# A change to a kernel

A Trainium2 kernel in Tile for eight cores. Each change is traced through the code before it is run; then its result is given, and at the end why.

## The reference

~~~python
import numpy as np
import jax
import jax.numpy as jnp
def _softmax(x, axis=-1):
    return jax.nn.softmax(x, axis=axis)
def _gelu(x):
    return jax.nn.gelu(x, approximate=True)
def _silu(x):
    return jax.nn.silu(x)
def _sigmoid(x):
    return jax.nn.sigmoid(x)
def _layernorm(x, axis=-1, eps=1e-05):
    m = jnp.mean(x, axis=axis, keepdims=True)
    v = jnp.var(x, axis=axis, keepdims=True)
    return (x - m) / jnp.sqrt(v + eps)
def _scatter_add(tgt, idx, src, axis=0):
    return tgt.at[idx].add(src)
def _segment_sum(src, seg, n):
    return jax.ops.segment_sum(src, seg, n)
kernel_name = 'mk_rec_standalone_d1_rec_r8_cd14e1'
def setup_float32(seed: int=0):
    np.random.seed(seed)
    _w = jnp.asarray
    def _rec_inputs():
        import jax
        import jax.numpy as jnp
        _rk = jax.random.key(0)
        r_F = -7.10856e-05 + 0.999911 * jax.random.normal(jax.random.fold_in(_rk, 1), (2048, 64, 128), jnp.float32)
        return r_F
    r_F = _rec_inputs()
    def _L0_rec_setup():
        import jax, jax.numpy as jnp
        import numpy as np
        B, NF, D = (1024, 64, 128)
        key = jax.random.key(0)
        k1, k2, k3, k4 = jax.random.split(key, 4)
        F = jax.random.normal(k1, (B, NF, D), dtype=jnp.float32)
        W = jax.random.normal(k2, (NF, NF, D), dtype=jnp.float32) * 0.05
        K_w = jax.random.normal(k3, (D, D), dtype=jnp.float32) * (1.0 / np.sqrt(D))
        Q_w = jax.random.normal(k4, (D, D), dtype=jnp.float32) * (1.0 / np.sqrt(D))
        return {'F': F, 'W': W, 'K_w': K_w, 'Q_w': Q_w}
    _L0_rec_all = _L0_rec_setup()
    _L0_rec_in = {k: v for k, v in _L0_rec_all.items() if k in ('W', 'K_w', 'Q_w')}
    del _L0_rec_all
    return {'r_F': r_F, 'L0_rec_W': _L0_rec_in['W'], 'L0_rec_K_w': _L0_rec_in['K_w'], 'L0_rec_Q_w': _L0_rec_in['Q_w']}
def reference_float32(r_F, L0_rec_W, L0_rec_K_w, L0_rec_Q_w):
    import jax
    import jax.numpy as jnp
    def _L0_rec_ref(F, W, K_w, Q_w):
        import jax, jax.numpy as jnp
        import numpy as np
        B, NF, D = (1024, 64, 128)
        Kf = jnp.einsum('bjd,ed->bje', F, K_w)
        S = jnp.einsum('bid,bjd->bij', F, Kf)
        out = jnp.einsum('bij,ijd->bid', S, W)
        out = out + jnp.einsum('bid,ed->bie', F, Q_w)
        return out
    y = _L0_rec_ref(r_F, L0_rec_W, L0_rec_K_w, L0_rec_Q_w)
    return y
_drawn_inputs = setup_float32
def setup_float32(seed=0):
    import zlib
    import numpy as np
    out = dict(_drawn_inputs(seed))
    spreads = {}
    factors = {}
    for name, (base, spread) in spreads.items():
        noise = np.random.default_rng([zlib.crc32(name.encode()), seed]).standard_normal(out[name].shape)
        drawn = base * np.exp(spread * noise) if base else spread * noise
        out[name] = jnp.asarray(drawn.astype(out[name].dtype))
    for name, factor in factors.items():
        out[name] = (out[name] * factor).astype(out[name].dtype)
    return out
def setup_inputs():
    return {k: jnp.asarray(v).astype(jnp.bfloat16) for k, v in setup_float32(0).items()}
def reference(**inputs):
    out = reference_float32(**{k: v.astype(jnp.float32) for k, v in inputs.items()})
    return jax.tree.map(lambda v: v.astype(jnp.bfloat16), out)
~~~

## The kernel

This version passes the check below.

~~~python
import contextlib
import numpy as np
from concourse import mybir
import concourse.bass as bass
from concourse.kernels.custom_comms.operand import get_peer_info
from concourse.libnrt import PhysicalAddress
from concourse.replica_groups import logical_to_physical_core_id
from concourse.masks import make_identity
BF = mybir.dt.bfloat16
F32 = mybir.dt.float32
ET = mybir.EngineType
NF, D = 64, 128
ROUNDS = [16] + [32] * 8 + [16]
NE = 3
NR = len(ROUNDS)
EARLY = sum(ROUNDS[:NE])
RU = 6
FBUFS = 2
FIRST = [(0, 0, 0), (0, 0, 1), (0, 2, 0), (0, 0, 4), (0, 1, 1), (0, 1, 4), (0, 2, 1),
         (0, 3, 0), (0, 2, 4), (0, 3, 1), (0, 3, 4), (1, 0, 0), (1, 1, 0),
         (1, 0, 1), (1, 2, 0), (1, 0, 4), (1, 1, 1), (1, 1, 4), (1, 2, 1), (2, 0, 0), (1, 2, 4)]
UNITS = [(r, slice(t, t + 8)) for r, nb in enumerate(ROUNDS) for t in range(0, nb // 2, 8)]
def ranks(r):
    return range(8) if r < NE else range(4, 8) if r == NR - 1 else range(1, 8)
def groups(u):
    return [(1, 4), (4, 8)] if u % RU < 3 and u < 2 * RU else [(max(1, ranks(UNITS[u][0])[0]), 8)]
def pieces(r, ts):
    cuts = [0, 2, 4, 6, 8] if r == 0 else [0, 2, 4, 8] if r == 1 and ts.start == 0 else [0, 4, 8] if r < 3 or (r, ts.start) == (3, 0) else [0, 8]
    return [slice(ts.start + a, ts.start + b) for a, b in zip(cuts, cuts[1:])]
def input_shard_spec():
    return {}
def diag(ap, step, n):
    l = [list(x) for x in ap.ap]
    return bass.AP(ap.tensor, ap.offset, l[:2] + [[step, n]] + l[2:])
def rank_pa(arm, rank):
    logical = arm.logical - arm.logical % 8 + rank
    phys = logical_to_physical_core_id(logical, arm.node_id_4)
    return PhysicalAddress.from_phys(phys, node_id=arm.node_id_4)
def batch0(rank, r):
    if r < NE:
        return 8 * sum(ROUNDS[:r]) + rank * ROUNDS[r]
    if r == NR - 1:
        return 8 * EARLY + (rank - 4) * ROUNDS[r]
    return 8 * EARLY + 4 * ROUNDS[-1] + 7 * sum(ROUNDS[NE:r]) + (rank - 1) * ROUNDS[r]
def rows(x, b0, nb):
    return x[b0:b0 + nb].rearrange("b (h t) d -> (b h) t d", t=nb // 2)
def kernel(tc, ins, outs):
    nc = tc.nc
    F, W, Kw, Qw = ins["r_F"], ins["L0_rec_W"], ins["L0_rec_K_w"], ins["L0_rec_Q_w"]
    out = outs[0]
    with contextlib.ExitStack() as es:
        E = es.enter_context
        const = E(tc.sbuf_pool(name="const", bufs=1))
        opool = E(tc.sbuf_pool(name="opool", bufs=1))
        work = E(tc.sbuf_pool(name="work", bufs=1))
        loads = E(tc.sbuf_pool(name="loads", bufs=1))
        rpool = E(tc.sbuf_pool(name="rpool", bufs=1))
        psum = E(tc.psum_pool(name="psum", bufs=1))
        osb = [opool.tile([128, nb // 2, D], BF, name=f"o{r}") for r, nb in enumerate(ROUNDS)]
        recv = [rpool.tile([128, 7, 8, D], BF, name=f"recv{k}") for k in range(RU)]
        wt = [const.tile([128, 16, D], BF, name=f"wt{k}") for k in range(2)]
        wsh = [const.tile([128, 2, D], BF, name=f"wsh{k}") for k in range(2)]
        ksb = const.tile([128, D], BF, name="ksb")
        qsb = const.tile([128, D], BF, name="qsb")
        qT = const.tile([128, D], BF, name="qT")
        ident = const.tile([128, 128], BF, name="ident")
        warm = const.tile([128, 512], BF, name="warm")
        scr = const.tile([128, 8], BF, name="scr")
        fts = {}
        def f_tile(r):
            T = ROUNDS[r] // 2
            bufs = 1 if T == 8 else FBUFS
            fts[r] = loads.tile([128, T, D], BF, name=f"f{T}", tag=f"f{T}", bufs=bufs)
        n_first = sum(1 for nb in ROUNDS[:NE] if nb == 16)
        for r in range(NE + 1):
            f_tile(r)
        pid = nc.scalar.partition_id()
        lsem = [tc.alloc_semaphore(f"ld{k}") for k in range(2)]
        def load_f(r):
            f_tile(r)
            n = ROUNDS[r]
            with tc.tile_critical(name=f"load{r}", done={(lsem[r % 2], 16): [fts[r]]}):
                nc.scalar.dma_start(
                    out=fts[r][:], in_=rows(F[bass.ds(pid * n + batch0(0, r), n)], 0, n),
                    cond=(pid != 0), cond_hint=True).then_inc(lsem[r % 2], 16)
        E(tc.manual_schedule())
        NU = len(UNITS)
        NC = NU - RU
        NP = sum(len(groups(u)) * len(pieces(*UNITS[u])) for u in range(RU))
        cc = E(tc.collective(replica_groups=[list(range(8))], shared_outs=[x[:] for x in recv] + [x[:] for x in wt],
                             sems=NP + RU + 3, alternate_barrier_sems=True))
        it = iter(cc.sems)
        rs = [[[next(it) for _ in groups(u)] for _ in pieces(*UNITS[u])] for u in range(RU)]
        for u in range(RU, NU):
            rs.append([rs[u - RU][-1][-len(groups(u)):]])
        cs = [next(it) for _ in range(RU)] * 2
        wsem = [next(it) for _ in range(2)]
        done = next(it)
        nc.gpsimd.dma_start(out=ksb[:], in_=Kw[:, :])
        make_identity(nc, ident[:])
        nc.vector.memset(warm[:], 0.0)
        nc.gpsimd.dma_start(out=qsb[:], in_=Qw[:, :])
        nc.scalar.copy(scr[:], warm[:, 0:8])
        st = {nb: [const.tile([128, 32, 128], BF, name=f"st{nb}_{k}") for k in range(nb // 16)] for nb in (16, 32)}
        nc.vector.memset(st[16][0][:], 0.0)
        nc.gpsimd.memset(st[32][0][:], 0.0)
        def after(x, y):
            tc.add_manual_dep(x.ins, y.ins.name, mybir.DependencyInfo(
                mybir.DependencyClass.Sync, mybir.DependencyReason.DATA))
        for arm in tc.SwitchCoreId([ET.SP], n=128):
            me = arm.logical % 8
            f0, f1 = (rows(F, batch0(me, r), ROUNDS[r]) for r in range(2))
            for h in range(2):
                nc.sync.dma_start(out=fts[0][:, h * 4:h * 4 + 4], in_=f0[:, h * 4:h * 4 + 4])
            for k in range(2):
                for h in range(2):
                    i0 = h * 32 + (me // 2) * 8 + k * 4 + (me % 2) * 2
                    last_shard = nc.sync.dma_start(out=wsh[k][h * 64:h * 64 + 64],
                                                   in_=W[i0:i0 + 2].rearrange("i j d -> j i d"))
                nc.sync.dma_start(out=fts[1][:, k * 8:k * 8 + 8], in_=f1[:, k * 8:k * 8 + 8])
        for k in range(2):
            inc = cc.remote_dma_broadcast_einops(wt[k][:].rearrange("p (r u) d -> p r (u d)", r=8),
                                                 wsh[k][:].rearrange("p u d -> p (u d)"),
                                                 remote_sem=wsem[k], repeat="R p f -> S p R f", local_sem=done)
            cc.wait_inc(wsem[k], inc, acquire=[wt[k][:]])
        nc.gpsimd.memset(st[32][1][:], 0.0)
        def evac(e, o, i):
            return nc.vector.tensor_copy(o, i) if e == 0 else nc.scalar.copy(o, i)
        pw = psum.tile([128, 512], F32, name="pw", tag="o1")
        def filler(n):
            for _ in range(n):
                nc.tensor.matmul(pw[:, 0:128], warm[:, 0:128], warm[:, 0:128], start=True, stop=True)
        ctx, left = {}, {}
        def begin(r):
            nb = ROUNDS[r]
            c = dict(nb=nb, T=nb // 2, nih=128 // nb, A=64 // nb, g={})
            c["ft"] = work.tile([128, nb, 64], BF, name="ft", tag="ft", bufs=3)
            c["ftc"] = c["ft"][:].rearrange("d b i -> d (b i)")
            c["ftf"] = c["ft"][:].rearrange("d b (h t) -> d (b h) t", t=c["T"])
            c["S"] = st[nb][r % len(st[nb])]
            ctx[r] = c
        def TR(r, k, tag=None):
            c = ctx[r]
            if r == 0:
                for h in range(2):
                    p = psum.tile([128, 4, 128], BF, name="pft", tag=f"{('ft', 's')[h]}{k}")
                    for t in range(2):
                        nc.tensor.transpose(p[:, t, :], fts[r][:, k * 4 + h * 2 + t, :], ident[:])
                    t0 = k * 4 + h * 2
                    evac(h, c["ftf"][:, :, t0:t0 + 2].rearrange("d p t -> d t p"), p[:, 0:2])
                return
            p = psum.tile([128, 4, 128], BF, name="pft", tag=tag or f"ft{k % 2}")
            for t in range(4):
                nc.tensor.transpose(p[:, t, :], fts[r][:, k * 4 + t, :], ident[:])
            evac(k % 2, c["ftf"][:, :, k * 4:k * 4 + 4].rearrange("d p t -> d t p"), p[:])
        def G(r, ch, tag=None):
            c = ctx[r]
            c["g"][ch] = g = work.tile([128, 512], BF, name="g", tag=f"g{ch % 2}", bufs=2)
            n = 256 if r == 0 else 512
            for h in range(512 // n):
                pg = psum.tile([128, n], F32, name="pg", tag=f"{('g', 'ft')[ch]}{h}" if r == 0 else tag or f"g{ch % 2}")
                b = ch * 512 + h * n
                nc.tensor.matmul(pg[:], ksb[:], c["ftc"][:, b:b + n], start=True, stop=True)
                evac(ch % 2 if r else h, g[:, h * n:(h + 1) * n], pg[:])
        def SS(r, ch, tag=None):
            c = ctx[r]
            A, T, nih, e, g = c["A"], c["T"], c["nih"], ch % 2, c["g"][ch]
            ps = psum.tile([128, 4, 128], F32, name="ps", tag=tag or f"s{e}")
            for q in range(4):
                b = ch * 512 + q * 128
                nc.tensor.matmul(ps[:, q, :], c["ftc"][:, b:b + 128], g[:, q * 128:q * 128 + 128],
                                 start=(q == 0), stop=(q == 3))
            n = T // (2 if r == 0 else 1)
            for t0 in range(0, T, n):
                for bp in range(2):
                    for ihp in range(2):
                        hs = slice(ihp * 64, ihp * 64 + 64)
                        c0 = bp * 64 + ihp * 32
                        src = ps[bp * 64:bp * 64 + 64, :, c0:c0 + 32].rearrange(
                            "p q (a t) -> p q a t", a=A)[:, :, :, t0:t0 + n]
                        b0 = ch * 8 + bp
                        base = c["S"][hs, t0 * A:(t0 + n) * A:A].rearrange("p t (b h) -> p h b t", h=nih)[
                            :, ihp * A, b0:ch * 8 + 8:2]
                        evac(e, diag(base, 128 + 1, A), src)
        def O(r, k, hs=None):
            c = ctx[r]
            A, T, S = c["A"], c["T"], c["S"]
            n = 2 if r == 0 or (r, k) == (1, 0) else 4
            for h in hs or range(4 // n):
                po = psum.tile([128, n, 128], F32, name="po", tag=f"o{(k + h + (n == 2 and r)) % 2}")
                t0 = k * 4 + h * n
                for t in range(n):
                    for a in range(A):
                        x = a * T + t0 + t
                        nc.tensor.matmul(po[:, t, :], S[:, (t0 + t) * A + a, :],
                                         wt[(x >> 2) & 1][:, (x >> 3) * 4 + (x & 3), :],
                                         start=(t == 0 and a == 0), stop=False)
                for t in range(n):
                    nc.tensor.matmul(po[:, t, :], c["ftf"][:, :, t0 + t], qT[:], start=False, stop=(t == n - 1))
                left[r, k, h] = evac(1 if (r, k) == (0, 1) else (k + h) % 2, osb[r][:, t0:t0 + n, :], po[:])
        def C(r):
            return ROUNDS[r] // 8
        def run(items):
            for x in items:
                x[0](*x[1:])
        def load(r):
            if NE < r < NR:
                load_f(r)
        def load_next(r):
            for arm in tc.SwitchCoreId([ET.SP], n=128):
                me = arm.logical % 8
                if me in ranks(r):
                    src = rows(F, batch0(me, r), ROUNDS[r])
                    n = 8 if me else 16
                    for t in range(0, 16, n):
                        ld = nc.sync.dma_start(out=fts[r][:, t:t + n], in_=src[:, t:t + n])
                        after(ld, left[r - 2, t // 8, 0] if me else last_shard)
        def q_transpose():
            pq = psum.tile([128, 128], BF, name="pq", tag="g0")
            nc.tensor.transpose(pq[:], qsb[:], ident[:])
            nc.vector.tensor_copy(qT[:], pq[:])
        run([(filler, 18), (begin, 0), (TR, 0, 0), (TR, 0, 1), (filler, 6),
             (G, 0, 0), (G, 0, 1), (filler, 4), (SS, 0, 0), (SS, 0, 1),
             (q_transpose,), (filler, 2), (begin, 1), (TR, 1, 0), (TR, 1, 1), (O, 0, 0),
             (TR, 1, 2, "g0"), (TR, 1, 3, "g1"), (O, 0, 1, [0]), (load_next, 2),
             (G, 1, 0, "ft0"), (G, 1, 1, "ft1"), (G, 1, 2), (G, 1, 3),
             (SS, 1, 0), (SS, 1, 1), (O, 0, 1, [1]), (SS, 1, 2, "ft0"), (SS, 1, 3, "ft1"),
             (begin, 2), (TR, 2, 0, "g0"), (TR, 2, 1, "g1"), (O, 1, 0), (TR, 2, 2), (TR, 2, 3), (O, 1, 1), (load_next, 3),
             (G, 2, 0), (G, 2, 1), (O, 1, 2), (SS, 2, 0), (SS, 2, 1), (G, 2, 2), (G, 2, 3), (O, 1, 3),
             (SS, 2, 2), (SS, 2, 3), (load, 4), (begin, 3), (TR, 3, 0), (TR, 3, 1), (O, 2, 0), (TR, 3, 2), (TR, 3, 3),
             (O, 2, 1), (G, 3, 0), (G, 3, 1), (begin, 4), (O, 2, 2), (SS, 3, 0), (SS, 3, 1), (G, 3, 2), (G, 3, 3),
             (TR, 4, 0), (TR, 4, 1), (O, 2, 3), (SS, 3, 2), (SS, 3, 3), (TR, 4, 2), (TR, 4, 3), (load, 5)])
        def has(f, r, k):
            if r < NR and k < C(r):
                f(r, k)
        for r in range(3, NR):
            if r + 2 < NR:
                begin(r + 2)
            O(r, 0)
            has(G, r + 1, 0), has(G, r + 1, 1)
            O(r, 1)
            has(O, r, 2)
            has(SS, r + 1, 0), has(SS, r + 1, 1)
            has(O, r, 3)
            has(G, r + 1, 2), has(G, r + 1, 3)
            has(TR, r + 2, 0), has(TR, r + 2, 1)
            has(SS, r + 1, 2), has(SS, r + 1, 3)
            has(TR, r + 2, 2), has(TR, r + 2, 3)
            load(r + 3)
        SP = nc.sync
        def store(r, q0, q1, buf, ts):
            nb, T, n = ROUNDS[r], ROUNDS[r] // 2, q1 - q0
            b0 = batch0(q0, r)
            dst = out[b0:b0 + n * nb].rearrange("(q b) (h t) d -> q (b h) t d", q=n, t=T)
            dst = dst.rearrange("q p t d -> p q t d")[:, :, ts]
            SP.dma_start(out=dst.rearrange("p q t d -> p q (t d)"), in_=buf.rearrange("p q t d -> p q (t d)"))
        for arm in tc.SwitchCoreId([ET.Pool, ET.SP], n=128):
            me = arm.logical % 8
            if me == 0:
                peers = {q: (rank_pa(arm, q), get_peer_info(arm.pa, rank_pa(arm, q)).peer_dma_mask) for q in range(1, 8)}
                inc = [0] + [bin(get_peer_info(pa, arm.pa).peer_dma_mask).count("1") for pa, _ in peers.values()]
                cc.wait_entry_barrier(synchronizes=[x[:] for x in recv])
                def arrive(u):
                    r, ts = UNITS[u]
                    for k, p in enumerate(pieces(r, ts)):
                        for (q0, q1), sem in zip(groups(u), rs[u][k]):
                            cc.wait_inc(sem, sum(inc[q0:q1]), acquire=[
                                recv[u % RU][:, q0 - 1:q1 - 1, p.start - ts.start:p.stop - ts.start]])
                acks = 0
                for u in range(RU):
                    arrive(u)
                todo = {}
                for u, (r, ts) in enumerate(UNITS):
                    for k, p in enumerate(pieces(r, ts)):
                        for q0, q1 in ([(0, 1)] if r < NE else []) + groups(u):
                            todo[u, k, q0] = (q1, p)
                todo[0, 0, 0] = (1, slice(0, todo.pop((0, 1, 0))[1].stop))
                order = FIRST + [x for x in todo if x not in FIRST]
                for n, (u, k, q0) in enumerate(order):
                    r, ts = UNITS[u]
                    buf = recv[u % RU]
                    q1, p = todo[u, k, q0]
                    step = max(1, 8 // (p.stop - p.start))
                    for q in range(q0, q1, step):
                        e = min(q + step, q1)
                        src = buf[:, q - 1:e - 1, p.start - ts.start:p.stop - ts.start] if q else osb[r][:, p].unsqueeze(1)
                        store(r, q, e, src, p)
                    if u in [x[0] for x in order[n + 1:]]:
                        continue
                    if u < NC:
                        for q in ranks(UNITS[u + RU][0]):
                            if q:
                                pa, m = peers[q]
                                cc.remote_sem_update(cs[u], pid=pa.pnc, routing_id=pa.rid,
                                                     dma_engine_mask=m & -m, release=[buf[:]], local_sem=done)
                                acks += 1
                        arrive(u + RU)
                cc.wait_inc(done, acks + 2 * nc.gpsimd.remote_dma_broadcast_local_sem_inc, block_collective=True)
            else:
                dst = rank_pa(arm, 0)
                m = get_peer_info(arm.pa, dst).peer_dma_mask
                for u, (r, ts) in enumerate(UNITS):
                    if me not in ranks(r):
                        continue
                    if u >= RU:
                        cc.wait_inc(cs[u - RU], 1, block_collective=True)
                    for k, p in enumerate(pieces(r, ts)):
                        sem = rs[u][k][[q0 <= me < q1 for q0, q1 in groups(u)].index(True)]
                        cc.remote_dma(recv[u % RU][:, me - 1, p.start - ts.start:p.stop - ts.start], osb[r][:, p],
                                      remote_sem=sem, pid=dst.pnc, routing_id=dst.rid, dma_engine_mask=m)
                cc.wait_inc(done, 2 * nc.gpsimd.remote_dma_broadcast_local_sem_inc, block_collective=True)
~~~

## The check

Each version is built for the chip and then run in the instruction-level simulator with its race detector on. The run must end, and the outputs must be finite and agree with the reference within bounds. A version can fail by a data race, a semaphore race, a deadlock, NaN or inf, wrong values, a read of memory that it has not written, or a refusal by the build. The simulator fills memory that was never written with NaN and refuses most reads of bytes that still belong to an earlier tile. Tile gives a tile its slot at its first write; tiles of one tag take their slots in the order in which the code first writes them, while other ready work may be reordered; a deadlock over slots is found when the kernel is built.

## Change 1, to the kernel above

~~~diff
--- before.py
+++ after.py
@@ -88,12 +88,12 @@
         NC = NU - RU
         NP = sum(len(groups(u)) * len(pieces(*UNITS[u])) for u in range(RU))
         cc = E(tc.collective(replica_groups=[list(range(8))], shared_outs=[x[:] for x in recv] + [x[:] for x in wt],
-                             sems=NP + RU + 3, alternate_barrier_sems=True))
+                             sems=NP + 4, alternate_barrier_sems=True))
         it = iter(cc.sems)
         rs = [[[next(it) for _ in groups(u)] for _ in pieces(*UNITS[u])] for u in range(RU)]
         for u in range(RU, NU):
             rs.append([rs[u - RU][-1][-len(groups(u)):]])
-        cs = [next(it) for _ in range(RU)] * 2
+        credit = next(it)
         wsem = [next(it) for _ in range(2)]
         done = next(it)
         nc.gpsimd.dma_start(out=ksb[:], in_=Kw[:, :])
@@ -291,7 +291,7 @@
                         for q in ranks(UNITS[u + RU][0]):
                             if q:
                                 pa, m = peers[q]
-                                cc.remote_sem_update(cs[u], pid=pa.pnc, routing_id=pa.rid,
+                                cc.remote_sem_update(credit, pid=pa.pnc, routing_id=pa.rid,
                                                      dma_engine_mask=m & -m, release=[buf[:]], local_sem=done)
                                 acks += 1
                         arrive(u + RU)
@@ -303,7 +303,7 @@
                     if me not in ranks(r):
                         continue
                     if u >= RU:
-                        cc.wait_inc(cs[u - RU], 1, block_collective=True)
+                        cc.wait_inc(credit, 1, block_collective=True)
                     for k, p in enumerate(pieces(r, ts)):
                         sem = rs[u][k][[q0 <= me < q1 for q0, q1 in groups(u)].index(True)]
                         cc.remote_dma(recv[u % RU][:, me - 1, p.start - ts.start:p.stop - ts.start], osb[r][:, p],
~~~

### Trace

1. The diff, hunk by hunk.
- Hunk 1a: the collective's `sems` goes from `NP + RU + 3` to `NP + 4`.
- Hunk 1b: `cs`, a list of six semaphores repeated twice, becomes one `credit`. The iterator now yields `credit`, two `wsem` and `done`.
- Hunk 2: rank 0's `remote_sem_update` for a freed `recv` slot raises `credit` instead of `cs[u]`.
- Hunk 3: a peer about to refill a slot waits on `credit` instead of `cs[u - RU]`.
No tile, bank, tag or shape changes.

2. Does the iterator run dry? `UNITS` has 1 + 8·2 + 1 = 18 entries, so NU = 18 and NC = 12. Pieces for u = 0..5 are 4, 3, 2, 2, 2, 2, and groups are 2, 2, 2, 1, 1, 1. NP = 8 + 6 + 4 + 2 + 2 + 2 = 24. After `rs`, four `next(it)` follow: 24 + 4 = 28 = `NP + 4`. The old number was 33. The allocation is exact.

3. Do sends and waits balance per peer? Rank 0 sends for u = 0..11 to `ranks(UNITS[u + RU][0])`, and a peer waits for u = 6..17 when `me in ranks(r)`. Units 6..16 belong to rounds 3..8, so ranks 1..7 each get 11 credits. Unit 17 is round 9, which adds one for ranks 4..7. Peers 1..3 wait 11 times and peers 4..7 wait 12 times. The counts agree, and `acks` still counts every update through `local_sem=done`. No missing credit makes a deadlock.

4. Are credits issued in unit order? `FIRST` ends `(1, 2, 1), (2, 0, 0), (1, 2, 4)`. Unit 0's last entry is `(0, 3, 4)` and unit 1's is `(1, 2, 4)`; the rest of `todo` goes on unit by unit from unit 2. The issue order is thus 0, 1, 2, ..., 11, matching the peers' wait order 6, 7, ..., 17. A credit carries no unit number any more, so it is this order alone that gives the count a meaning.

5. How many credits can be outstanding on one semaphore? In the old code `cs[0]` serves u = 0 and u = 6. Credit 6 has `release=[buf[:]]` for unit 6's data, which the peer sends only after `cc.wait_inc(cs[0], 1, ...)`. The second increment therefore follows the first wait, and each semaphore has one increment pending. In the new code, credit 0 releases `recv[0]` and credit 1 releases `recv[1]`. Unit 1's data was sent with no credit, since `if u >= RU` excludes it. Credit 1's buffer release therefore does not depend on the peer having waited for credit 0.

6. Might `arrive(u + RU)` between the credits restore that order? After credit 0 rank 0 writes `arrive(6)`, whose `cc.wait_inc(sem, sum(...), acquire=[...])` lacks `block_collective=True`. The peer's waits and the final `done` wait do have it. The printed form ties the arrival to the acquired part of `recv[0]`, read by unit 6's stores, which stand after those of units 1..5. Nothing printed makes credit 1 wait for unit 6. How the builder lowers the non-blocking form is left out; were it to hold the Pool queue, credits would be serialized after all.

7. What meets the first wait, then? Take peer 1 delayed before unit 6 (its `osb[3]` is late). Rank 0 can finish storing units 0 and 1 and issue both credits: the semaphore may read 2. The wait for unit 6 needs one increment; either credit 0's or credit 1's can supply it. In the middle, unit 10 needs the fifth increment while credits 4 and 5 may both be in flight. At the end, unit 17 on peer 4 needs all twelve, so only that last count is unambiguous.

8. Can completion order close it? Both updates use `dma_engine_mask=m & -m`, the same lowest engine for a peer. The Trainium skill's DMA page says a strongly ordered semaphore write lands after earlier writes of that SDMA engine, but it also warns that two DMAs in flight sharing one semaphore make an intermediate count ambiguous and asks for one semaphore per in-flight slot. Whether `remote_sem_update` uses such a strongly ordered write is not printed. The bytes may well be safe, since Pool issues credit 1 after credit 0's release; the identity of the increment that meets the wait is not fixed by a wait.

9. The other semaphores: `rs`, `wsem` and `done` keep their positions and totals, with waits for full sums. They close.

10. Weighing: counts, allocation and issue order are sound, so deadlock, wrong values and a build refusal are unlikely. The remaining fault is that up to six slots' credits share one semaphore and are waited for one at a time. The forecast is a semaphore race at a peer's wait for unit 6, with some chance of passing if same-engine updates or the arrival waits count as ordering.

Verdict before the run: it fails with a semaphore race (chance of passing: 30 in 100).

### Result

The version failed with a semaphore race.

~~~text
concourse.bass_interp.WorkerRaceCondition: Worker process crashed during simulation: 4 (exit code 1), 5 (exit code 1), 6 (exit code 1), 7 (exit code 1)
Worker 4 raised bass_rust.SemaphoreRace: core 0 (I-3197) increments semaphore 127:collective_24_88 from 1 to 2 and is ordered neither after Pool (I-18934)'s wait for it >= 1 nor after core 0 (I-3176) (incremented it to 1), which that wait counted: on hardware it may land first and be what that wait saw instead.
(The other workers' errors are in this exception's `raised`, and on stderr.)
~~~

## Trying a fix

Step 7 found it: on worker 4, I-18934's wait for semaphore 127 >= 1 is unit 6's; core 0's I-3176 is credit 0 and I-3197 credit 1. `arrive(u + RU)` must hold Pool, so each later credit follows every peer's preceding wait.

~~~diff
--- before.py
+++ after.py
@@ -266,5 +266,6 @@
                         for (q0, q1), sem in zip(groups(u), rs[u][k]):
                             cc.wait_inc(sem, sum(inc[q0:q1]), acquire=[
-                                recv[u % RU][:, q0 - 1:q1 - 1, p.start - ts.start:p.stop - ts.start]])
+                                recv[u % RU][:, q0 - 1:q1 - 1, p.start - ts.start:p.stop - ts.start]],
+                                block_collective=u >= RU)
                 acks = 0
                 for u in range(RU):
~~~

A peer sends unit 6 after its wait for credit 0; rank 0 now sends credit 1 only after unit 6 arrived from all peers, and so on to credit 11. Unit `u + RU` needs only credits up to `u`, so no cycle appears, and no count changes. The first six arrivals stay non-blocking. The main risk is `acquire=` together with `block_collective=True`, a combination the kernel has not used before. Chance of passing: 80 in 100.

The patched version passed the check.

The pass confirms that holding Pool at each refill's arrival orders the credits; it was not run on a chip. The patch cures the fault and keeps the single `credit`. It gives up overlap: credit `u + 1` to any peer waits until unit `u + RU` has come from every sending peer, more than the per-peer rule needs. Unit 17's blocking arrival precedes no credit and could stay non-blocking.

## Why change 1 failed

The rule, from the message, is that an increment the wait did not count must be ordered after that wait, or after the increments that it counted.

Before the change `cs[u]` gave this. The next credit on a slot's semaphore followed stores of data that the peer had sent after its previous wait. The plain `arrive(u + RU)` orders later accesses of its own slot and holds no engine, so it could not do the same for the next credit, which releases another slot.

The Trainium skill's DMA page says that a strongly ordered increment lands after earlier writes of its SDMA engine, and both credits use `m & -m`; the message counts no such order.

On a chip, only the checker objects (not run): Pool issues credit 1 after credit 0's release, so either one arriving first still means that `recv[0]` is free.

The trace in hindsight. The forecast was right. Step 5 decided it: credit 1's release "does not depend on the peer having waited for credit 0", and step 7 put the ambiguity at unit 6's wait. The totals of steps 2 and 3 hold when recounted: 18 units, NP = 24, 28 semaphores against 33, and 11 or 12 credits per peer. Step 9 is false on one harmless point: `rs` keeps its position, while `wsem` and `done` move from indices 30 to 32 of `cc.sems` to 25 to 27.

Step 6 left open how the non-blocking `cc.wait_inc` is lowered; it holds no engine, so it does not serialize credits of different slots. Its remark that a wait holding Pool would serialize them fits the patched version, which passed. Step 8 left open whether sharing one engine orders the updates; the message shows that the detector does not count it. Its guess that the bytes are safe follows from Pool's order.

To carry over. When per-slot credit semaphores are merged into one, check that each further credit is ordered after the receiver's wait for the previous one, or after the increments that this wait counted. Matching totals and sender issue order do not give that, and a non-blocking `cc.wait_inc` between the sends does not give it by itself, though it does where the next credit follows accesses of the buffers it acquires.
